# A change to a kernel

A Trainium2 kernel in raw Bass. Each change is traced through the code before it is run; then its result is given, and at the end why.

## The inputs

From the reference program:

~~~python
kernel_name = 'mk_cond_seq_d4_seqx_r8_96ba7b'
~~~

The reference program's inputs, by name, type and shape:

~~~text
x: float32 [16, 128, 128]
itok_B_0_7: int32 [16]
itok_B_6_14: int32 [16]
condB_theta: float32 [16]
condB_phi: float32 [16]
itok_B_0_15: int32 [16]
L0_cond_Wi: float32 [8, 128, 512]
L0_cond_bi: float32 [8, 512]
L0_cond_Wo: float32 [8, 512, 128]
L0_cond_bo: float32 [8, 128]
L0_cond_gamma: float32 [8, 128]
L0_cond_beta: float32 [8, 128]
L1_cond_ln_g: float32 [128]
L1_cond_ln_b: float32 [128]
L1_cond_subj_emb: float32 [32, 64]
L1_cond_hyp_w1: float32 [64, 128]
L1_cond_hyp_b1: float32 [128]
L1_cond_hyp_w2: float32 [128, 128]
L1_cond_hyp_b2: float32 [128]
L1_cond_sty_w1: float32 [128, 64]
L1_cond_sty_b1: float32 [64]
L1_cond_sty_w2: float32 [64, 256]
L1_cond_sty_b2: float32 [256]
L1_cond_router_w: float32 [128, 8]
L1_cond_exp_w1: float32 [8, 128, 512]
L1_cond_exp_b1: float32 [8, 512]
L1_cond_exp_w2: float32 [8, 512, 128]
L1_cond_exp_b2: float32 [8, 128]
L3_cond_down_W: float32 [32, 128]
L3_cond_down_b: float32 [32]
L3_cond_up_W: float32 [128, 32]
L3_cond_up_b: float32 [128]
L3_cond_expert_W: float32 [16, 32, 32]
L3_cond_expert_b: float32 [16, 32]
L3_cond_domain_emb: float32 [16, 32]
L3_cond_ln_gamma: float32 [128]
L3_cond_ln_beta: float32 [128]
~~~

## The kernel

This version passes the check below. Parts that the changes do not touch are left out, as marked.

~~~python
from contextlib import ExitStack
import concourse.bass as bass
from concourse import mybir
F32 = mybir.dt.float32
BF16 = mybir.dt.bfloat16
I32 = mybir.dt.int32
U32 = mybir.dt.uint32
ALU = mybir.AluOpType
ACT = mybir.ActivationFunctionType
AX = mybir.AxisListType
P = 128
ROUND = 12582912.0
TWO_PI_HI = 6.28125
TWO_PI_LO = 0.0019353071795864769
PI = 3.1415925
FAR = 1.0e6
def small_layout(sizes):
    at, cols = {}, 0
    for name, width in sizes:
        at[name] = (cols, width)
        cols += width
    return at, cols
def conditional_layers_kernel(nc, x, ids3, l0_wi, l0_wo, l0_rows, small_in, exp_w1, exp_w2, exp_b2,
                              l3_w, l3_rows, out, small_sizes, subjects):
    NB, S, D = x.shape
    E0, _, FF = l0_wi.shape
    E1 = exp_w1.shape[0]
    at, small_cols = small_layout(small_sizes)
    NS = subjects
    SE, SH, SM = (at[name][1] for name in ("emb", "hyp_w1", "sty_w1"))
    E3, A, _ = l3_w.shape
    FC = FF // P
    GS = 4
    NG = NB // GS
    GW = GS * D
    TOPK = 2
    NROW = NB * S
    BLOCKS = (TOPK * NROW + E1 * (P - 1)) // P
    KT = TOPK * NB
    ACT_HOTS = 12
    WARM_BLOCKS, WARM_L3 = 3, 10
    W0_SLOTS = 6
    WARM_START = 4
    LOOPS = 3
    RING, AHEAD = 8, 7
    EARLY = 2
    LAG = 2
    assert S == P and D == P and GW == 512 and FC * P == 512
    h_dram = nc.dram_tensor("h_rows", (NROW, D), F32, kind="Internal").ap()
    y_dram = nc.dram_tensor("expert_rows", (TOPK * NROW, D), F32, kind="Internal").ap()
    with ExitStack() as ctx:
        def sb(name, shape, dt=F32):
            return ctx.enter_context(nc.sbuf_tensor(name, shape, dt))
        def sem(name):
            return ctx.enter_context(nc.semaphore(name))
        bank = [ctx.enter_context(nc.psum_tensor(f"bank{i}", [P, 512], F32)) for i in range(8)]
        ident = sb("ident", [P, P])
        behind = sb("behind", [P, P], BF16)
        ones_bf = sb("ones_bf", [P, P], BF16)
        ones_row = sb("ones_row", [1, NB])
        warm = sb("warm", [1, NB])
        minus_half = sb("minus_half", [P, 16])
        col_i = sb("col_i", [P, P], I32)
        col_f = sb("col_f", [P, P])
        col_bf = sb("col_bf", [P, P], BF16)
        part_i = sb("part_i", [P, 1], I32)
        part_f = sb("part_f", [P, 1])
        scan_mask = sb("scan_mask", [P, E1, NB])
        ids = sb("ids", [NS, 3, NB], I32)
        ids_f = sb("ids_f", [NS, 3, NB])
        id3_clip = sb("id3_clip", [NS, NB])
        id3_clip_i = sb("id3_clip_i", [1, NB], I32)
        valid = sb("valid", [NS, NB])
        invalid = sb("invalid", [NS, NB])
        pick_subj = sb("pick_subj", [NS, NB])
        pick_l3 = sb("pick_l3", [E3, NB])
        pick_l3_valid = sb("pick_l3_valid", [E3, NB])
        assert small_cols == small_in.shape[1]
        small = sb("small", [P, small_cols])
        col = {name: first for name, (first, _) in at.items()}
        part = lambda name, rows: small[0:rows, at[name][0]:at[name][0] + at[name][1]]
        cols = small
        R_BI, R_B1, R_H1, R_H2, R_S1, R_S2, R_LG, R_LB, R_DB = (
            col[n] for n in ("l0_bi", "exp_b1", "hyp_b1", "hyp_b2", "sty_b1", "sty_b2", "ln_g", "ln_b", "down_b"))
        S_SIGN = col["sign"]
        angle = part("angle", P)
        arg = sb("arg", [P, 2, NB])
        turns = sb("turns", [P, 2, NB])
        trig = sb("trig", [P, 2, NB])
        rot_same = sb("rot_same", [P, NB])
        rot_swap = sb("rot_swap", [P, NB])
        emb_sb = part("emb", NS)
        hw1 = part("hyp_w1", SE)
        hw2 = part("hyp_w2", SH)
        sw1 = part("sty_w1", SH)
        sw2 = part("sty_w2", SM)
        hyp_a = sb("hyp_a", [SE, NB])
        hyp_b = sb("hyp_b", [SH, NB])
        hyp_c = sb("hyp_c", [SH, NB])
        hyp_d = sb("hyp_d", [SM, NB])
        g_pre = sb("g_pre", [P, NB])
        g_abs = sb("g_abs", [P, NB])
        g_exp = sb("g_exp", [P, NB])
        g_ln = sb("g_ln", [P, NB])
        g_pos = sb("g_pos", [P, NB])
        film_g = sb("film_g", [P, NB])
        film_b = sb("film_b", [P, NB])
        g_sq = sb("g_sq", [P, 1])
        rw = part("router_w", P)
        x_sb = sb("x_sb", [P, NB, D])
# ... lines 111 to 134 left out
        blk = sb("blk", [P, E1])
        blk_end = sb("blk_end", [P, E1])
        blk_start = sb("blk_start", [P, E1])
        slot_e = sb("slot_e", [P, TOPK, E1, NB])
        slot = sb("slot", [P, KT])
        blk_of = sb("blk_of", [P, KT])
        in_blk = sb("in_blk", [P, KT])
        hot_in = sb("hot_in", [P, KT, P], BF16)
        hot_blk = sb("hot_blk", [P, KT, 2, BLOCKS], BF16)
        hot_tmp = sb("hot_tmp", [P, KT, BLOCKS], BF16)
        minus_in_blk = sb("minus_in_blk", [P, ACT_HOTS])
        hot_off = sb("hot_off", [P, ACT_HOTS, P])
        blk_of_bf = sb("blk_of_bf", [P, KT], BF16)
        dest = sb("dest", [P, BLOCKS])
        wrap = sb("wrap", [P, BLOCKS])
        src_f = sb("src_f", [P, BLOCKS])
        pad = sb("pad", [P, BLOCKS])
        src_i = sb("src_i", [P, BLOCKS], I32)
        dest_i = sb("dest_i", [P, BLOCKS], I32)
        exp_cmp = sb("exp_cmp", [1, BLOCKS, E1])
        exp_f = sb("exp_f", [1, BLOCKS])
        exp_i = sb("exp_i", [1, BLOCKS], I32)
        soft = sb("soft", [P, NB, 8])
        soft_in = sb("soft_in", [P, NB, 8])
# ... lines 159 to 167 left out
        def of_rows0(size):
            first = taken[0]
            taken[0] += size
            assert taken[0] <= NB * 3 * D
            return flat0[:, first:first + size]
# ... lines 173 to 250 left out
        a_hot = sem("a_hot")
        v_hot = sem("v_hot")
        g_hot = sem("g_hot")
        p_inv = sem("p_inv")
        v_idx = sem("v_idx")
        v_exp = sem("v_exp")
        g_w3 = sem("g_w3")
        p_m3 = sem("p_m3")
# ... lines 259 to 287 left out
            def __init__(self, eng, s):
                self.eng, self.s, self.n = eng, s, 0
            def do(self, ins):
                self.n += 1
                return ins.then_inc(self.s, 1)
            def settle(self):
                self.eng.wait_ge(self.s, self.n)
# ... lines 295 to 303 left out
        def _(sp):
            sp.dma_start(ids[:].rearrange("p k b -> p (k b)"), row(ids3).to_broadcast([NS, 3 * NB])).then_inc(l_ids, 16)
            sp.wait_ge(l_ids, 16)
            for b in range(NB):
# ... lines 308 to 315 left out
                sp.dma_start(rows0[:, b].rearrange("p i d -> p (i d)"),
                             l0_rows[bass.ds(e, 1)].rearrange("o i d -> o (i d)").to_broadcast([P, 3 * D]))\
                    .then_inc(l_rows0[b // GS], 16)
            sp.wait_ge(v_ids, 1)
# ... lines 320 to 322 left out
            for i in range(E1):
                sp.dma_start(w1[:, i, :], exp_w1[i]).then_inc(l_w1, 16)
                sp.dma_start(w2[:, i], exp_w2[i].rearrange("(c p) d -> p c d", p=P)).then_inc(l_w1, 16)
            sp.dma_start(b2_tab[:], exp_b2.rearrange("(o e) d -> o e d", o=1).to_broadcast([P, E1, D]))\
                .then_inc(l_w1, 16)
            sp.wait_ge(v_pro, 7)
# ... lines 329 to 343 left out
        def _(pool):
# ... lines 345 to 358 left out
            pool.wait_ge(k_pool, 10)
            g_.affine_select(out=behind[:], in_=behind[:], compare_op=ALU.is_ge, fill=0.0, base=0,
                             pattern=[[-1, P]], channel_multiplier=1).then_inc(k_pool, 1)
            g_.memset(scan_mask[:, :, 0:1], 0.0).then_inc(k_pool, 1)
# ... lines 363 to 366 left out
            def add_bo(g):
                pool.wait_ge(l_x[g], 16)
                pool.wait_ge(l_rows0[g], 16 * GS)
                if g >= 2:
                    pool.wait_ge(p_sum, g - 1)
                bs = slice(GS * g, GS * (g + 1))
                g_.tensor_tensor(x_bo[:, g % 2], x_sb[:, bs, :], rows0[:, bs, 0, :], ALU.add).then_inc(g_xbo, 1)
            turn = [0]
            def power(kind):
                turn[0] += 1
                pool.wait_ge(v_var, turn[0])
                g_.tensor_tensor(rstd[:, kind, :], veps[:, kind, :], minus_half[:, 0:GS], ALU.pow)\
                    .then_inc(g_rstd, 1)
            def scale_shift(g):
                pool.wait_ge(v_z0, g + 1)
                bs = slice(GS * g, GS * (g + 1))
                ch.do(g_.tensor_tensor(zg[:, g % 2], z0[:, g % 2], rows0[:, bs, 1, :], ALU.mult))
                ch.settle()
                g_.tensor_tensor(x1[:, bs, :], zg[:, g % 2], rows0[:, bs, 2, :], ALU.add).then_inc(g_x1, 1)
# ... lines 386 to 395 left out
            pool.wait_ge(v_ids, 1)
            over_a = lambda v: v[0:A, :].rearrange("p (b o) -> p b o", o=1).to_broadcast([A, NB, A])
            ch.do(g_.tensor_tensor(w3v[:], w3[:], over_a(valid), ALU.mult))
            ch.do(g_.tensor_tensor(eye3[:], eye3[:], over_a(invalid), ALU.mult))
# ... lines 400 to 402 left out
            pool.wait_ge(v_tmp, 1)
            g_.tensor_tensor(hot_blk[:, :, 1, :], hot_tmp[:],
                             col_bf[:, 1:KT + 1].rearrange("p (j o) -> p j o", o=1).to_broadcast([P, KT, BLOCKS]),
                             ALU.mult).then_inc(g_hot, 1)
            pool.wait_ge(v_idx, 1)
            for i in range(2):
                pool.wait_ge(st_h[i], 16 * NG // 2)
            def gather(n):
                if n >= RING:
                    pool.wait_ge(p_gT, n - RING + 1)
                g_.indirect_dma_start(got[:, n % RING, :], None, h_dram,
                                      bass.IndirectOffsetOnAxis(ap=src_i[:, n:n + 1], axis=0))\
                    .then_inc(gat[n % RING], 16)
            def scatter(n):
                if n == 0:
                    pool.wait_ge(v_idx, 2)
                pool.wait_ge(v_y, n + 1)
                g_.indirect_dma_start(y_dram, bass.IndirectOffsetOnAxis(ap=dest_i[:, n:n + 1], axis=0),
                                      y_blk[:, n % 4, :], None,
                                      bounds_check=TOPK * NROW - 1, oob_is_err=False)\
                    .then_inc(sca[n % 4], 16)
# ... lines 424 to 429 left out
            def power3(g):
                pool.wait_ge(v_var3, g + 1)
                g_.tensor_tensor(rs3[:, g % 2, :], ve3[:, g % 2, :], minus_half[:, 0:GS], ALU.pow)\
                    .then_inc(g_rstd3, 1)
            def shift3(g):
                if g == 1:
                    pool.wait_ge(v_zg3, 1)
                else:
                    pool.wait_ge(a_z3, g + 1)
                    ch.do(g_.tensor_tensor(zg3[:, g % 2], z3[:, g % 2],
                                           g3.rearrange("p (o d) -> p o d", o=1).to_broadcast([P, GS, D]), ALU.mult))
                    ch.settle()
                if g >= 2:
                    pool.wait_ge(s_out[g % 2], 16 * (g // 2))
                g_.tensor_tensor(o3[:, g % 2], zg3[:, g % 2],
                                 be3.rearrange("p (o d) -> p o d", o=1).to_broadcast([P, GS, D]), ALU.add)\
                    .then_inc(g_o3, 1)
            pool.wait_ge(l_rows3, 16)
# ... lines 448 to 453 left out
        def _(act):
            a_ = nc.scalar
            def store_rows(g):
                act.wait_ge(p_rt, g + 1)
                if g >= 2:
                    act.wait_ge(st_h[g % 2], 16 * (g // 2))
                a_.activation(h_row[:, g % 2], bank[7][:], ACT.Copy).then_inc(a_hrow, 1)
                act.wait_ge(a_hrow, g + 1)
                act.dma_start(h_dram.rearrange("(t p) d -> p t d", p=P)[:, GS * g:GS * (g + 1), :], h_row[:, g % 2])\
                    .then_inc(st_h[g % 2], 16)
            def load_x(g):
                act.dma_start(x_sb[:, GS * g:GS * (g + 1), :],
                              x[GS * g:GS * (g + 1)].rearrange("b s d -> s b d")).then_inc(l_x[g], 16)
# ... lines 467 to 470 left out
            def evac_xT(g):
                act.wait_ge(p_xT, g + 1)
                if g >= 2:
                    act.wait_ge(p_up, GS * (g - 1))
                a_.activation(xT[:, g % 2, :], bank[0][:], ACT.Copy).then_inc(a_xT, 1)
            def film_h(g):
                act.wait_ge(v_film, g + 1)
                if g >= 2:
                    act.wait_ge(p_rt, g - 1)
                for k in range(GS):
                    a_.activation(hT[:, g % 2, k * P:(k + 1) * P], bank[5][:, k * P:(k + 1) * P],
                                  ACT.Identity, bias=film[:, g % 2, 1, k:k + 1],
                                  scale=film[:, g % 2, 0, k:k + 1]).then_inc(a_hT, 1)
# ... lines 484 to 487 left out
            for b in range(NB):
# ... lines 489 to 496 left out
                g, k = divmod(b, GS)
                if k == 1 and g + 1 < NG:
                    evac_xT(g + 1)
                if k == 2 and g + 2 < NG:
                    load_x(g + 2)
                if b == GS + 3:
                    act.dma_start(rows3[:].rearrange("p i d -> p (i d)"),
                                  row(l3_rows.rearrange("i d -> (i d)")).to_broadcast([P, 3 * D]))\
                        .then_inc(l_rows3, 16)
                if b == GS + 3:
# ... lines 507 to 509 left out
                    a_.activation(g_ln[:], g_exp[:], ACT.Ln, bias=1.0).then_inc(a_soft, 1)
                if k == 0 and g >= 3:
                    film_h(g - 3)
                if k == 2 and g >= 3:
                    store_rows(g - 3)
            act.wait_ge(v_arg, 1)
# ... lines 516 to 519 left out
            act.wait_ge(v_min, 1)
            for j in range(ACT_HOTS):
                last = a_.activation(hot_off[:, j, :], col_f[:], ACT.Abs, bias=minus_in_blk[:, j:j + 1])
            last.then_inc(a_off, 1)
            act.wait_ge(a_off, 1)
            a_.activation(hot_in[:, KT - ACT_HOTS:KT, :], hot_off[:], ACT.Relu, bias=1.0, scale=-1.0)\
                .then_inc(a_hot, 1)
            for i in range(4):
# ... lines 528 to 531 left out
            def hidden(turn, k):
                n = turn * RING + k
                e = act.value_load(exp_i[0:1, bass.ds(n, 1)], min_val=0, max_val=E1 - 1)
                act.wait_ge(p_u, n + 1)
                if k >= 2:
                    act.wait_ge(p_y, n - 1)
                for c in range(FC):
                    last = a_.activation(hid[:, k % 2, c, :], bank[k % 2][:, c * P:(c + 1) * P], ACT.Relu,
                                         bias=cols[:, bass.ds(e * FC + (R_B1 + c), 1)])
                last.then_inc(a_hid, 1)
            act.wait_ge(v_exp, 1)
            for k in range(RING):
                hidden(0, k)
# ... lines 545 to 554 left out
            def evac_uT(g):
                act.wait_ge(p_uT, g + 1)
                if g >= 2:
                    act.wait_ge(p_res3, g - 1)
                a_.activation(uT[:, g % 2, :], bank[g % 2][:], ACT.Copy).then_inc(a_uT, 1)
            def gelu3(g):
                act.wait_ge(p_dn3, g + 1)
                if g >= 2:
                    act.wait_ge(p_up3, g - 1)
                a_.activation(a3[0:A, g % 2, :], bank[2 + g % 2][0:A, :], ACT.Gelu,
                              bias=cols[0:A, R_DB:R_DB + 1]).then_inc(a_gelu3, 1)
            def norm3(g):
                act.wait_ge(v_nmr3, g + 1)
                if g >= 2:
                    act.wait_ge(g_o3, g - 1)
                for k in range(GS if g < NG - 1 else GS // 2):
                    last = a_.activation(z3[:, g % 2, k, :], bank[4 + g][:, k * P:(k + 1) * P], ACT.Identity,
                                         bias=nmr3[:, g % 2, k:k + 1], scale=rs3[:, g % 2, k:k + 1])
                last.then_inc(a_z3, 1)
# ... lines 574 to 582 left out
        def _(pe):
            t_ = nc.tensor
            def mm(out_, lhsT, rhs, start=True, stop=True):
                return t_.matmul(out_, lhsT, rhs, start=start, stop=stop)
            def x_transposes(g):
                pe.wait_ge(l_x[g], 16)
                if g >= 1:
                    pe.wait_ge(a_xT, g)
                for k in range(GS):
                    last = t_.transpose(bank[0][:, k * P:(k + 1) * P], x_sb[:, GS * g + k, :], ident[:])
                last.then_inc(p_xT, 1)
            def keep_warm(n, rhs):
                for _ in range(n):
                    mm(bank[6][:, 0:rhs.shape[1]], ident[:], rhs).then_inc(p_warm, 1)
# ... lines 597 to 617 left out
            def up(b):
                pe.wait_ge(a_xT, b // GS + 1)
                pe.wait_ge(l_w0[b % W0_SLOTS], 32 * (b // W0_SLOTS + 1))
                if b >= 2:
                    pe.wait_ge(a_gelu, b - 1)
                for c in range(FC):
                    last = mm(bank[1 + b % 2][:, c * P:(c + 1) * P], wi[:, b % W0_SLOTS, c * P:(c + 1) * P],
                              xT[:, (b // GS) % 2, (b % GS) * P:(b % GS + 1) * P])
                last.then_inc(p_up, 1)
            def down(b):
                g, k = divmod(b, GS)
                pe.wait_ge(a_gelu, b + 1)
                if k == 0 and g >= 2:
                    pe.wait_ge(v_z0, g - 1)
                for c in range(FC):
                    last = mm(bank[3 + g % 2][:, k * P:(k + 1) * P], act0[:, b % 2, c, :], wo[:, b % W0_SLOTS, c, :],
                              start=(k == 0 and c == 0), stop=False)
                last.then_inc(p_down, 1)
                if k == GS - 1:
                    pe.wait_ge(g_xbo, g + 1)
                    mm(bank[3 + g % 2][:], ident[:], x_bo[:, g % 2].rearrange("p k d -> p (k d)"), start=False)\
                        .then_inc(p_sum, 1)
            def z_transposes(g):
                if g >= 1:
                    pe.wait_ge(a_hT, GS * g)
                else:
                    pe.wait_ge(v_pro, 6)
                for k in range(GS):
                    pe.wait_ge(v_z1, GS * g + k + 1)
                    last = t_.transpose(bank[5][:, k * P:(k + 1) * P], z1[:, g % 2, k, :], ident[:])
                last.then_inc(p_zT, 1)
            def route(g):
                if g >= 1:
                    pe.wait_ge(a_hrow, g)
                    pe.wait_ge(v_top, g)
                else:
                    pe.wait_ge(v_pro, 6)
                for k in range(GS):
                    pe.wait_ge(a_hT, GS * g + k + 1)
                    last = mm(bank[6][:, k * E1:(k + 1) * E1], hT[:, g % 2, k * P:(k + 1) * P], rw)
                last.then_inc(p_logit, 1)
                for k in range(GS):
                    last = t_.transpose(bank[7][:, k * P:(k + 1) * P], hT[:, g % 2, k * P:(k + 1) * P], ident[:])
                last.then_inc(p_rt, 1)
            hypernetwork(0)
            keep_warm(WARM_START, ident[:])
            for b in range(NB):
                g, k = divmod(b, GS)
                if k == 1 and g + 1 < NG:
                    x_transposes(g + 1)
                up(b)
                if b < 4:
                    hypernetwork(b + 1)
                if b >= 1:
                    down(b - 1)
                if k == 1 and g >= 3:
                    route(g - 3)
                if k == 1 and g >= 2:
                    z_transposes(g - 2)
            down(NB - 1)
            def l3_matrix(b):
                last = mm(bank[1 + b // GS][0:A, (b % GS) * D:(b % GS + 1) * D], w3v[:, b, :], uwT)
                if b % GS == GS - 1:
                    last.then_inc(p_m3, 1)
            pe.wait_ge(v_pro, 6)
            pe.wait_ge(a_xT, NG)
            pe.wait_ge(l_rows3, 16)
            mm(q_bias3, c3[:], uwT, stop=False)
            mm(q_bias3, ones_row[:], ub, start=False).then_inc(p_pro, 1)
            route(NG - 3)
            z_transposes(NG - 2)
            route(NG - 2)
            z_transposes(NG - 1)
            pe.wait_ge(g_w3, 1)
            pe.wait_ge(v_z0, NG)
            for b in range(NB // 4):
                l3_matrix(b)
            route(NG - 1)
            pe.wait_ge(v_top, NG)
            mm(bank[6][:, 128:256], behind[:], both[:].rearrange("p e t -> p (e t)"))
            mm(bank[6][:, 256:384], ones_bf[:], both[:].rearrange("p e t -> p (e t)")).then_inc(p_rank, 1)
            for b in range(NB // 4, NB):
                l3_matrix(b)
            pe.wait_ge(v_hot, 1)
            pe.wait_ge(g_hot, 1)
            pe.wait_ge(v_pro, 7)
            for j in range(KT):
                if j == KT - ACT_HOTS:
                    pe.wait_ge(a_hot, 1)
                if j % 4 == 0 and j < KT - ACT_HOTS:
                    pe.wait_ge(v_hot, j // 4 + 2)
                last = mm(bank[5][:, 0:2 * BLOCKS], hot_in[:, j, :],
                          hot_blk[:, j].rearrange("p a n -> p (a n)"), start=(j == 0), stop=(j == KT - 1))
            last.then_inc(p_inv, 1)
            pe.wait_ge(l_w1, 16 * (2 * E1 + 1))
            keep_warm(WARM_BLOCKS, w1[:, 0, :])
            pe.wait_ge(a_m3, 4)
            pe.wait_ge(v_idx, 1)
            pe.wait_ge(a_hrow, NG)
            def rows_T(turn, k):
                pe.wait_ge(gat[k % RING], 16 * (turn + (k // RING + 1)))
                if k >= 2:
                    pe.wait_ge(v_gT, turn * RING + (k - 1))
                t_.transpose(bank[6 + k % 2][:, 0:P], got[:, k % RING, :], ident[:]).then_inc(p_gT, 1)
            def blk_up(turn, k):
                n = turn * RING + k
                pe.wait_ge(v_gT, n + 1)
                pe.wait_ge(v_w1, n + 1)
                if k >= 2:
                    pe.wait_ge(a_hid, n - 1)
                for c in range(FC):
                    last = mm(bank[k % 2][:, c * P:(c + 1) * P], w1_now[:, k % 2, c * P:(c + 1) * P],
                              gotT[:, k % 2, :])
                last.then_inc(p_u, 1)
            def blk_down(turn, k, e):
                n = turn * RING + k
                pe.wait_ge(a_hid, n + 1)
                if k >= 2:
                    pe.wait_ge(v_y, n - 1)
                for c in range(FC):
                    last = mm(bank[4 + k % 2][:, 0:D], hid[:, k % 2, c, :],
                              w2[:, bass.ds(e, 1), c, :].rearrange("p o d -> p (o d)"),
                              start=(c == 0), stop=(c == FC - 1))
                last.then_inc(p_y, 1)
            def blk_step(turn, k):
                if k >= LAG + EARLY:
                    e = pe.value_load(exp_i[0:1, bass.ds(turn * RING + (k - LAG), 1)], min_val=0, max_val=E1 - 1)
                if k < BLOCKS:
                    blk_up(turn, k)
                if k + 1 < BLOCKS:
                    rows_T(turn, k + 1)
                if 1 <= k <= EARLY:
                    blk_down(0, k - 1, pe.value_load(exp_i[0:1, k - 1:k], min_val=0, max_val=E1 - 1))
                elif k >= LAG + EARLY:
                    blk_down(turn, k - LAG, e)
            rows_T(0, 0)
            for k in range(RING):
                blk_step(0, k)
            with pe.Fori(0, LOOPS) as turn:
                for k in range(RING, 2 * RING):
                    blk_step(turn, k)
            for k in range((LOOPS + 1) * RING, BLOCKS + LAG):
                blk_step(0, k)
            keep_warm(WARM_L3, w1[:, 0, :])
            def l3_T(g):
                pe.wait_ge(v_u3, GS * (g + 1))
                if g >= 2:
                    pe.wait_ge(a_uT, g - 1)
                for k in range(GS):
                    last = t_.transpose(bank[g % 2][:, k * P:(k + 1) * P], u_b[:, g % 2, k, :], ident[:])
                last.then_inc(p_uT, 1)
            def l3_down(g):
                pe.wait_ge(a_uT, g + 1)
                if g >= 2:
                    pe.wait_ge(a_gelu3, g - 1)
                for k in range(GS):
                    last = mm(bank[2 + g % 2][0:A, k * P:(k + 1) * P], dw_rot[:, GS * g + k, :],
                              uT[:, g % 2, k * P:(k + 1) * P])
                last.then_inc(p_dn3, 1)
            def l3_residual(g):
                for k in range(GS):
                    ks = slice(k * P, (k + 1) * P)
                    last = mm(bank[4 + g][:, ks], uT[:, g % 2, ks], rot[:, GS * g + k, :],
                              start=(k == 0), stop=False)
                last.then_inc(p_res3, 1)
            def l3_up(g):
                pe.wait_ge(a_gelu3, g + 1)
                for k in range(GS):
                    ks = slice(k * P, (k + 1) * P)
                    last = mm(bank[4 + g][:, ks], a3[:, g % 2, ks], m3[:, GS * g + k, :], start=False,
                              stop=(k == GS - 1))
                last.then_inc(p_up3, 1)
# ... lines 790 to 800 left out
        def _(dve):
# ... lines 802 to 804 left out
            dve.wait_ge(k_pool, 4)
            v_.tensor_copy(col_f[:], col_i[:]).then_inc(k_dve, 1)
            v_.tensor_copy(col_bf[:], col_i[:]).then_inc(k_dve, 1)
            v_.tensor_copy(part_f[:], part_i[:]).then_inc(k_dve, 1)
            dve.wait_ge(l_ids, 16)
            do(v_.tensor_copy(ids_f[:], ids[:]))
            settle()
            dve.wait_ge(k_dve, 3)
            do(v_.tensor_scalar(id3_clip[:], ids_f[:, 2, :], 0.0, float(E3 - 1), ALU.max, ALU.min))
            do(v_.tensor_scalar(invalid[:], ids_f[:, 2, :], 0.0, None, ALU.is_ge))
            do(v_.tensor_scalar(pick_subj[:], ids_f[:, 1, :], part_f[0:NS, 0:1], None, ALU.is_equal))
            do(v_.tensor_scalar(pick_l3_valid[:], ids_f[0:E3, 2, :], part_f[0:E3, 0:1], None, ALU.is_equal))
            settle()
            do(v_.tensor_copy(id3_clip_i[:], id3_clip[0:1, :]))
            do(v_.tensor_scalar(pick_l3[:], id3_clip[0:E3, :], part_f[0:E3, 0:1], None, ALU.is_equal))
            do(v_.scalar_tensor_tensor(out=valid[:], in0=ids_f[:, 2, :], scalar=float(E3), in1=invalid[:],
                                       op0=ALU.is_lt, op1=ALU.mult))
            settle()
            v_.tensor_scalar(invalid[:], valid[:], -1.0, 1.0, ALU.mult, ALU.add).then_inc(v_ids, 1)
            dve.wait_ge(l_small, 16)
            do(v_.tensor_copy(arg[:, 0, :], angle))
            do(v_.tensor_scalar(arg[:, 1, :], angle, 1.5707963267948966, None, ALU.add))
            settle()
            do(v_.tensor_scalar(turns[:], arg[:], 0.15915494309189535, ROUND, ALU.mult, ALU.add))
            settle()
            do(v_.tensor_scalar(turns[:], turns[:], -ROUND, None, ALU.add))
            settle()
            do(v_.scalar_tensor_tensor(out=arg[:], in0=turns[:], scalar=-TWO_PI_HI, in1=arg[:],
# ... lines 833 to 836 left out
            settle()
            v_.tensor_scalar(arg[:], arg[:], PI, -PI, ALU.min, ALU.max).then_inc(v_arg, 1)
            dve.wait_ge(p_pro, 1)
            v_.tensor_copy(hyp_a[:], q_se[0:SE]).then_inc(v_pro, 1)
            dve.wait_ge(p_pro, 2)
            v_.tensor_scalar(hyp_b[:], q_h1, cols[:, R_H1:R_H1 + 1], 0.0, ALU.add, ALU.max).then_inc(v_pro, 1)
            dve.wait_ge(p_pro, 3)
            v_.tensor_scalar(hyp_c[:], q_h2, cols[:, R_H2:R_H2 + 1], None, ALU.add).then_inc(v_pro, 1)
            dve.wait_ge(p_pro, 4)
            v_.tensor_scalar(hyp_d[:], q_s1[0:SM], cols[0:SM, R_S1:R_S1 + 1], 0.0, ALU.add, ALU.max)\
                .then_inc(v_pro, 1)
            dve.wait_ge(p_pro, 5)
            do(v_.tensor_scalar(g_pre[:], q_ga, cols[:, R_S2:R_S2 + 1], None, ALU.add))
            v_.tensor_scalar(film_b[:], q_be, cols[:, R_S2 + 1:R_S2 + 2], None, ALU.add).then_inc(v_pro, 1)
            settle()
            v_.scalar_tensor_tensor(out=g_abs[:], in0=g_pre[:], scalar=-1.0, in1=g_pre[:],
# ... lines 853 to 858 left out
            def film_gain():
                dve.wait_ge(a_soft, 1)
                do(v_.tensor_tensor(film_g[:], g_pos[:], g_ln[:], ALU.add))
                settle()
            def stats(kind, src):
                for k in range(GS):
                    do(v_.bn_stats(st[:, kind, k, :], src(k)))
                settle()
                for k in range(GS):
                    do(v_.bn_aggr(mv[:, kind, k, :], st[:, kind, k, :]))
                settle()
            def l0_stats(g):
                dve.wait_ge(p_sum, g + 1)
                stats(0, lambda k: bank[3 + g % 2][:, k * P:(k + 1) * P])
                v_.tensor_scalar(veps[:, 0, :], mv[:, 0, :, 1], 1e-12, None, ALU.add).then_inc(v_var, 1)
            turns_of_power = [(0, 0), (1, 0)]
            for g in range(1, NG):
                turns_of_power += [(0, g), (2, g - 1), (1, g)]
            turns_of_power.append((2, NG - 1))
            def normalise(dst, src, kind, g):
                dve.wait_ge(g_rstd, turns_of_power.index((kind, g)) + 1)
                return [v_.tensor_scalar(dst[:, k, :], src(k), mv[:, kind, k, 0:1], rstd[:, kind, k:k + 1],
                                         ALU.subtract, ALU.mult) for k in range(GS)]
            def l0_norm(g):
                if g >= 2:
                    dve.wait_ge(g_x1, g - 1)
                normalise(z0[:, g % 2], lambda k: bank[3 + g % 2][:, k * P:(k + 1) * P], 0, g)[-1].then_inc(v_z0, 1)
            def l1_stats(g):
                dve.wait_ge(g_x1, g + 1)
                stats(1, lambda k: x1[:, GS * g + k, :])
                v_.tensor_scalar(veps[:, 1, :], mv[:, 1, :, 1], 1e-5, None, ALU.add).then_inc(v_var, 1)
            def l1_norm(g):
                if g >= 2:
                    dve.wait_ge(p_zT, g - 1)
                for ins in normalise(z1[:, g % 2], lambda k: x1[:, GS * g + k, :], 1, g):
                    ins.then_inc(v_z1, 1)
            g_col, b_col = cols[:, R_LG:R_LG + 1], cols[:, R_LB:R_LB + 1]
            def row_stats(g):
                dve.wait_ge(p_zT, g + 1)
                stats(2, lambda k: bank[5][:, k * P:(k + 1) * P])
                v_.tensor_scalar(veps[:, 2, :], mv[:, 2, :, 1], g_sq[:], 1e-8, ALU.mult, ALU.add)\
                    .then_inc(v_var, 1)
                if g >= 2:
                    dve.wait_ge(a_hT, GS * (g - 1))
                f = film[:, g % 2]
                do(v_.tensor_scalar(f[:, 2, :], mv[:, 2, :, 0], g_col, b_col, ALU.mult, ALU.add))
                settle()
                do(v_.tensor_scalar(f[:, 3, :], f[:, 2, :], -1.0, b_col, ALU.mult, ALU.add))
            def film_factors(g):
                dve.wait_ge(g_rstd, turns_of_power.index((2, g)) + 1)
                bs = slice(GS * g, GS * (g + 1))
                f = film[:, g % 2]
                do(v_.tensor_tensor(f[:, 4, :], rstd[:, 2, :], film_g[:, bs], ALU.mult))
                settle()
                do(v_.tensor_scalar(f[:, 0, :], f[:, 4, :], g_col, None, ALU.mult))
                do(v_.tensor_tensor(f[:, 5, :], f[:, 4, :], f[:, 3, :], ALU.mult))
                settle()
                v_.tensor_tensor(f[:, 1, :], f[:, 5, :], film_b[:, bs], ALU.add).then_inc(v_film, 1)
            def top2(g):
# ... lines 918 to 925 left out
                for c in range(TOPK):
                    do(v_.tensor_tensor(pick[:, c, :, ts],
                                        col_f[:, 0:E1].rearrange("p (e o) -> p e o", o=1).to_broadcast([P, E1, GS]),
                                        top_i[:, :, c].rearrange("p (o t) -> p o t", o=1).to_broadcast([P, E1, GS]),
                                        ALU.is_equal))
                settle()
                v_.tensor_tensor(both[:, :, ts], pick[:, 0, :, ts], pick[:, 1, :, ts], ALU.add).then_inc(v_top, 1)
            for g in range(NG):
                l0_stats(g)
                if g >= 1:
                    l1_norm(g - 1)
                l0_norm(g)
                if g >= 1:
                    row_stats(g - 1)
                if g == 1:
                    film_gain()
                if g >= 2:
                    top2(g - 2)
                if g >= 1:
                    film_factors(g - 1)
                l1_stats(g)
            l1_norm(NG - 1)
            row_stats(NG - 1)
            film_factors(NG - 1)
            top2(NG - 2)
            dve.wait_ge(p_pro, 7)
            v_.tensor_copy(bias3[:], q_bias3).then_inc(v_pro, 1)
            top2(NG - 1)
            dve.wait_ge(p_rank, 1)
            flat = lambda t: t[:].rearrange("p e t -> p (e t)")
            do(v_.tensor_tensor_scan(flat(run), flat(scan_mask), bank[6][:, 256:384], 0.0, ALU.mult, ALU.add))
            settle()
            do(v_.tensor_scalar(blk[:], run[:, :, NB - 1], float(P - 1) - (P - 1) / 2, 1.0 / P, ALU.add, ALU.mult))
            do(v_.tensor_tensor(flat(pos), flat(run), bank[6][:, 128:256], ALU.add))
            settle()
            do(v_.tensor_scalar(blk[:], blk[:], ROUND, -ROUND, ALU.add, ALU.add))
            settle()
            do(v_.tensor_tensor_scan(blk_end[:], scan_mask[:, :, 1], blk[:], 0.0, ALU.mult, ALU.add))
            settle()
            do(v_.tensor_tensor(blk_start[:], blk_end[:], blk[:], ALU.subtract))
            settle()
            do(v_.scalar_tensor_tensor(out=pos[:], in0=blk_start[:].rearrange("p (e o) -> p e o", o=1)
                                       .to_broadcast([P, E1, NB]), scalar=float(P), in1=pos[:],
                                       op0=ALU.mult, op1=ALU.add))
            settle()
            do(v_.tensor_tensor(slot_e[:].rearrange("p k e t -> p k (e t)"),
                                pick[:].rearrange("p k e t -> p k (e t)"),
                                pos[:].rearrange("p (o e) t -> p o (e t)", o=1).to_broadcast([P, TOPK, E1 * NB]),
                                ALU.mult))
            settle()
            do(v_.tensor_reduce(slot[:].rearrange("p (k t) -> p k t", k=TOPK),
                                slot_e[:].rearrange("p k e t -> p k t e"), AX.X, ALU.add))
            settle()
            do(v_.tensor_scalar(blk_of[:], slot[:], -(P - 1) / 2, 1.0 / P, ALU.add, ALU.mult))
            settle()
            do(v_.tensor_scalar(blk_of[:], blk_of[:], ROUND, -ROUND, ALU.add, ALU.add))
            settle()
            do(v_.scalar_tensor_tensor(out=in_blk[:], in0=blk_of[:], scalar=-float(P), in1=slot[:],
                                       op0=ALU.mult, op1=ALU.add))
            do(v_.tensor_copy(blk_of_bf[:], blk_of[:]))
            settle()
            v_.tensor_scalar(minus_in_blk[:], in_blk[:, KT - ACT_HOTS:KT], -1.0, None, ALU.mult).then_inc(v_min, 1)
            settle()
            v_.tensor_tensor(hot_tmp[:], col_bf[:, 0:BLOCKS].rearrange("p (o n) -> p o n", o=1)
                                .to_broadcast([P, KT, BLOCKS]),
                                blk_of_bf[:].rearrange("p (j o) -> p j o", o=1).to_broadcast([P, KT, BLOCKS]),
                                ALU.is_equal).then_inc(v_tmp, 1)
            dve.wait_ge(v_tmp, 1)
            v_.tensor_scalar(hot_blk[:, :, 0, :], hot_tmp[:], part_f[:], None, ALU.mult).then_inc(v_hot, 1)
            for j in range(KT - ACT_HOTS):
                last = v_.tensor_scalar(hot_in[:, j, :], col_bf[:], in_blk[:, j:j + 1], None, ALU.is_equal)
                if j % 4 == 3:
                    last.then_inc(v_hot, 1)
            do(v_.tensor_tensor(exp_cmp[:], col_f[0:1, 0:BLOCKS].rearrange("p (n o) -> p n o", o=1)
                                .to_broadcast([1, BLOCKS, E1]),
                                blk_end[0:1, :].rearrange("p (o e) -> p o e", o=1).to_broadcast([1, BLOCKS, E1]),
                                ALU.is_ge))
            settle()
            do(v_.tensor_reduce(exp_f[:], exp_cmp[:], AX.X, ALU.add))
            settle()
            v_.tensor_scalar(exp_i[:], exp_f[:], float(E1 - 1), None, ALU.min).then_inc(v_exp, 1)
            dve.wait_ge(p_inv, 1)
            do(v_.tensor_copy(wrap[:], bank[5][:, 0:BLOCKS]))
            settle()
            do(v_.scalar_tensor_tensor(out=dest[:], in0=bank[5][:, BLOCKS:2 * BLOCKS], scalar=float(P),
                                       in1=wrap[:], op0=ALU.mult, op1=ALU.add))
            settle()
            do(v_.tensor_scalar(wrap[:], dest[:], float(NROW + P), -float(NROW), ALU.is_ge, ALU.mult))
            do(v_.tensor_scalar(pad[:], dest[:], float(P), FAR, ALU.is_lt, ALU.mult))
            settle()
            do(v_.scalar_tensor_tensor(out=src_f[:], in0=dest[:], scalar=-float(P), in1=wrap[:],
                                       op0=ALU.add, op1=ALU.add))
            settle()
            v_.tensor_scalar(src_i[:], src_f[:], 0.0, None, ALU.max).then_inc(v_idx, 1)
            v_.scalar_tensor_tensor(out=dest_i[:], in0=dest[:], scalar=-float(P), in1=pad[:],
                                    op0=ALU.add, op1=ALU.add).then_inc(v_idx, 1)
            v_.tensor_tensor(soft_in[:], top_v[:], top_v[:, :, 0:1].to_broadcast([P, NB, 8]), ALU.subtract)\
                .then_inc(v_smax, 1)
            def gate_values():
                dve.wait_ge(a_sexp, 1)
                do(v_.tensor_reduce(soft_s[:, 0, :], soft[:], AX.X, ALU.add))
                settle()
                do(v_.reciprocal(soft_s[:, 1, :], soft_s[:, 0, :]))
                settle()
                do(v_.tensor_tensor(soft[:], soft[:], soft_s[:, 1, :].rearrange("p (t o) -> p t o", o=1)
                                    .to_broadcast([P, NB, 8]), ALU.mult))
                settle()
                do(v_.tensor_tensor(soft_s[:, 2, :], soft[:, :, 0], soft[:, :, 1], ALU.add))
                settle()
                do(v_.reciprocal(soft_s[:, 3, :], soft_s[:, 2, :]))
                settle()
                for c in range(TOPK):
                    last = v_.tensor_tensor(gates[:, c, :], soft[:, :, c], soft_s[:, 3, :], ALU.mult)
                    if c == 0:
                        do(last)
                last.then_inc(v_gate, 1)
            swapped = lambda ap: ap.rearrange("p (q j) -> p q j", j=2)[:, :, ::-1]
            paired = lambda ap: ap.rearrange("p (q j) -> p q j", j=2)
            def rotation(b):
                dve.wait_ge(v_rot, b + 1)
                v_.tensor_scalar(rot_diag, ident[:], rot_same[:, b:b + 1], None, ALU.mult).then_inc(v_diag, 1)
                dve.wait_ge(v_diag, b + 1)
                v_.scalar_tensor_tensor(out=paired(rot[:, b, :]), in0=swapped(ident[:]),
                                        scalar=rot_swap[:, b:b + 1], in1=paired(rot_diag),
                                        op0=ALU.mult, op1=ALU.add).then_inc(v_rot, 1)
            def rotation_factors():
                dve.wait_ge(a_trig, 1)
                do(v_.tensor_copy(rot_same[:], trig[:, 1, :]))
                v_.tensor_scalar(rot_swap[:], trig[:, 0, :], small[:, S_SIGN:S_SIGN + 1], None, ALU.mult)\
                    .then_inc(v_rot, 1)
                settle()
                dve.wait_ge(v_rot, 1)
            def down_rotated(step):
                over_b = lambda t: t.rearrange("p (o a) -> p o a", o=1).to_broadcast([P, NB, A])
                over_a_ = lambda t: t[:].rearrange("p (b o) -> p b o", o=1).to_broadcast([P, NB, A])
                if step == 0:
                    do(v_.tensor_tensor(dw_rot, over_b(dwT), over_a_(rot_same), ALU.mult))
                if step == 1:
                    do(v_.tensor_tensor(dw_tmp, over_b(dwT_sw), over_a_(rot_swap), ALU.mult))
                if step == 2:
                    settle()
                    do(v_.tensor_tensor(dw_rot, dw_rot, dw_tmp, ALU.add))
            expert = {}
            def load_expert(n):
                expert[n] = dve.value_load(exp_i[0:1, n:n + 1], min_val=0, max_val=E1 - 1)
            def rows_T(n):
                dve.wait_ge(p_gT, n + 1)
                if n >= 2:
                    dve.wait_ge(p_u, n - 1)
                v_.tensor_copy(gotT[:, n % 2, :], bank[6 + n % 2][:, 0:P]).then_inc(v_gT, 1)
            def stage_w1(n):
                if n >= 2:
                    dve.wait_ge(p_u, n - 1)
                v_.tensor_copy(w1_now[:, n % 2, :], w1[:, bass.ds(expert[n], 1), :].rearrange("p o f -> p (o f)"))\
                    .then_inc(v_w1, 1)
            def add_b2(n):
                dve.wait_ge(p_y, n + 1)
                if n >= 4:
                    dve.wait_ge(sca[n % 4], 16 * (n // 4))
                v_.tensor_tensor(y_blk[:, n % 4, :], bank[4 + n % 2][:, 0:D],
                                 b2_tab[:, bass.ds(expert.pop(n), 1), :].rearrange("p o d -> p (o d)"), ALU.add)\
                    .then_inc(v_y, 1)
            dve.wait_ge(l_w1, 16 * (2 * E1 + 1))
            load_expert(0)
            load_expert(1)
            gate_values()
            stage_w1(0)
            rows_T(0)
            for k in range(BLOCKS + LAG):
                if k + 1 < BLOCKS:
                    stage_w1(k + 1)
                    rows_T(k + 1)
                if k + 2 < BLOCKS:
                    load_expert(k + 2)
                if 1 <= k <= EARLY:
                    add_b2(k - 1)
                elif k >= LAG + EARLY:
                    add_b2(k - LAG)
                if k == 3:
                    rotation_factors()
                elif 4 <= k < 7:
                    down_rotated(k - 4)
                elif RING <= k < RING + NB:
                    rotation(k - RING)
            def combine(g):
                dve.wait_ge(l_y[g], 32)
                for k in range(GS):
                    t = GS * g + k
                    do(v_.scalar_tensor_tensor(out=u_a[:, g % 2, k, :], in0=y_in[:, g, 0, k, :],
                                               scalar=gates[:, 0, t:t + 1], in1=x1[:, t, :],
                                               op0=ALU.mult, op1=ALU.add))
                settle()
                if g >= 2:
                    dve.wait_ge(p_uT, g - 1)
                for k in range(GS):
                    t = GS * g + k
                    v_.scalar_tensor_tensor(out=u_b[:, g % 2, k, :], in0=y_in[:, g, 1, k, :],
                                            scalar=gates[:, 1, t:t + 1], in1=u_a[:, g % 2, k, :],
                                            op0=ALU.mult, op1=ALU.add).then_inc(v_u3, 1)
            def stats3(g):
                dve.wait_ge(p_up3, g + 1)
                for k in range(GS):
                    do(v_.bn_stats(st3[:, k, :], bank[4 + g][:, k * P:(k + 1) * P]))
                settle()
                for k in range(GS):
                    do(v_.bn_aggr(mv3[:, g % 2, k, :], st3[:, k, :]))
                settle()
                v_.tensor_scalar(ve3[:, g % 2, :], mv3[:, g % 2, :, 1], 1e-5, None, ALU.add).then_inc(v_var3, 1)
            def shift_of_norm3(g):
                dve.wait_ge(g_rstd3, g + 1)
                if g >= 2:
                    dve.wait_ge(a_z3, g - 1)
                v_.scalar_tensor_tensor(out=nmr3[:, g % 2, :], in0=mv3[:, g % 2, :, 0], scalar=-1.0,
                                        in1=rs3[:, g % 2, :], op0=ALU.mult, op1=ALU.mult).then_inc(v_nmr3, 1)
            def scale3():
                g = 1
                dve.wait_ge(a_z3, g + 1)
                v_.tensor_tensor(zg3[:, g % 2], z3[:, g % 2],
                                 g3.rearrange("p (o d) -> p o d", o=1).to_broadcast([P, GS, D]), ALU.mult)\
                    .then_inc(v_zg3, 1)
            def last_scale_shift():
                g = NG - 1
                over_k = lambda v: v.rearrange("p (o d) -> p o d", o=1).to_broadcast([P, GS, D])
                dve.wait_ge(g_o3, g - 1)
                dve.wait_ge(a_z3, g + 1)
                for k in range(GS // 2, GS):
                    do(v_.tensor_scalar(z3[:, g % 2, k, :], bank[4 + g][:, k * P:(k + 1) * P],
                                        rs3[:, g % 2, k:k + 1], nmr3[:, g % 2, k:k + 1], ALU.mult, ALU.add))
                settle()
                do(v_.tensor_tensor(zg3[:, g % 2], z3[:, g % 2], over_k(g3), ALU.mult))
                settle()
                dve.wait_ge(s_out[g % 2], 16 * (g // 2))
                v_.tensor_tensor(o3[:, g % 2], zg3[:, g % 2], over_k(be3), ALU.add).then_inc(v_o3, 1)
            dve.wait_ge(l_rows3, 16)
# ... lines 1160 to 1172 left out
def kernel(**inputs):
# ... lines 1174 to 1179 left out
    def columns(v):
        v = v.reshape(-1, min(v.shape[-1], P))
        return _np.pad(v.T, ((0, P - v.shape[1]), (0, 0)))
    def down(m):
        return _np.pad(m, ((0, P - m.shape[0]), (0, 0)))
# ... lines 1185 to 1187 left out
    small = [
        ("angle", _np.tile(_np.stack([th, th, ph, ph]), (d // 4, 1))),
        ("sign", _np.tile(_np.array([[-1.0], [1.0]], _np.float32), (d // 2, 1))),
# ... lines 1191 to 1226 left out
    for name, v in laid_out:
        v = _np.ascontiguousarray(v)
        arrays[f"in_{name}"] = v
        args.append(nc.dram_tensor(f"in_{name}", v.shape, _mybir.dt.from_np(v.dtype), kind="ExternalInput").ap())
    args.append(nc.dram_tensor("out_dram", a["x"].shape, _mybir.dt.float32, kind="ExternalOutput").ap())
# ... lines 1232 to 1236 left out
~~~

## The check

Each version is built for the chip and then run in the instruction-level simulator with its race detector on. The run must end, and the outputs must be finite and agree with the reference within bounds. A version can fail by a data race, a semaphore race, a deadlock, NaN or inf, wrong values, a read of memory that it has not written, or a refusal by the build. The simulator fills memory that was never written with NaN and refuses most reads of bytes that still belong to an earlier tile. The race detector takes semaphore waits and drains, with what follows from them, as order. Queue order serves between TensorE's matmuls and transposes, except in the row-tile case below; on another engine it does not order a compute instruction's write after an earlier compute instruction's read, whatever the distance. It also counts as data races, when nothing orders them, two engines on one PSUM bank and 32-partition quadrant, reads included; two matmuls from different row tiles of one tiling mode into one bank and quadrant; and two Pool instructions in which different Q7 cores both read or both write the same 16 partitions, the cores being counted from each operand's start partition. A wait on an engine's compute instruction covers its earlier compute instructions. Most reads of SBUF or PSUM bytes last written under another tensor's name are refused, padding included.

## Change 1, to the kernel above

~~~diff
--- before.py
+++ after.py
@@ -37,7 +37,7 @@
     NROW = NB * S
     BLOCKS = (TOPK * NROW + E1 * (P - 1)) // P
     KT = TOPK * NB
-    ACT_HOTS = 12
+    ACT_HOTS = 13
     WARM_BLOCKS, WARM_L3 = 3, 10
     W0_SLOTS = 6
     WARM_START = 4
@@ -701,19 +701,21 @@
             pe.wait_ge(v_hot, 1)
             pe.wait_ge(g_hot, 1)
             pe.wait_ge(v_pro, 7)
-            for j in range(KT):
-                if j == KT - ACT_HOTS:
+            order = list(range(KT - ACT_HOTS, KT)) + list(range(KT - ACT_HOTS))
+            for j in order:
+                if j == order[0]:
                     pe.wait_ge(a_hot, 1)
                 if j % 4 == 0 and j < KT - ACT_HOTS:
                     pe.wait_ge(v_hot, j // 4 + 2)
                 last = mm(bank[5][:, 0:2 * BLOCKS], hot_in[:, j, :],
-                          hot_blk[:, j].rearrange("p a n -> p (a n)"), start=(j == 0), stop=(j == KT - 1))
+                          hot_blk[:, j].rearrange("p a n -> p (a n)"), start=(j == order[0]), stop=(j == order[-1]))
             last.then_inc(p_inv, 1)
             pe.wait_ge(l_w1, 16 * (2 * E1 + 1))
             keep_warm(WARM_BLOCKS, w1[:, 0, :])
             pe.wait_ge(a_m3, 4)
             pe.wait_ge(v_idx, 1)
             pe.wait_ge(a_hrow, NG)
+            pe.wait_ge(v_exp, 1)
             def rows_T(turn, k):
                 pe.wait_ge(gat[k % RING], 16 * (turn + (k // RING + 1)))
                 if k >= 2:
@@ -996,6 +998,21 @@
                 last = v_.tensor_scalar(hot_in[:, j, :], col_bf[:], in_blk[:, j:j + 1], None, ALU.is_equal)
                 if j % 4 == 3:
                     last.then_inc(v_hot, 1)
+            dve.wait_ge(p_inv, 1)
+            do(v_.tensor_copy(wrap[:], bank[5][:, 0:BLOCKS]))
+            settle()
+            do(v_.scalar_tensor_tensor(out=dest[:], in0=bank[5][:, BLOCKS:2 * BLOCKS], scalar=float(P),
+                                       in1=wrap[:], op0=ALU.mult, op1=ALU.add))
+            settle()
+            do(v_.tensor_scalar(wrap[:], dest[:], float(NROW + P), -float(NROW), ALU.is_ge, ALU.mult))
+            do(v_.tensor_scalar(pad[:], dest[:], float(P), FAR, ALU.is_lt, ALU.mult))
+            settle()
+            do(v_.scalar_tensor_tensor(out=src_f[:], in0=dest[:], scalar=-float(P), in1=wrap[:],
+                                       op0=ALU.add, op1=ALU.add))
+            settle()
+            v_.tensor_scalar(src_i[:], src_f[:], 0.0, None, ALU.max).then_inc(v_idx, 1)
+            v_.scalar_tensor_tensor(out=dest_i[:], in0=dest[:], scalar=-float(P), in1=pad[:],
+                                    op0=ALU.add, op1=ALU.add).then_inc(v_idx, 1)
             do(v_.tensor_tensor(exp_cmp[:], col_f[0:1, 0:BLOCKS].rearrange("p (n o) -> p n o", o=1)
                                 .to_broadcast([1, BLOCKS, E1]),
                                 blk_end[0:1, :].rearrange("p (o e) -> p o e", o=1).to_broadcast([1, BLOCKS, E1]),
@@ -1004,21 +1021,6 @@
             do(v_.tensor_reduce(exp_f[:], exp_cmp[:], AX.X, ALU.add))
             settle()
             v_.tensor_scalar(exp_i[:], exp_f[:], float(E1 - 1), None, ALU.min).then_inc(v_exp, 1)
-            dve.wait_ge(p_inv, 1)
-            do(v_.tensor_copy(wrap[:], bank[5][:, 0:BLOCKS]))
-            settle()
-            do(v_.scalar_tensor_tensor(out=dest[:], in0=bank[5][:, BLOCKS:2 * BLOCKS], scalar=float(P),
-                                       in1=wrap[:], op0=ALU.mult, op1=ALU.add))
-            settle()
-            do(v_.tensor_scalar(wrap[:], dest[:], float(NROW + P), -float(NROW), ALU.is_ge, ALU.mult))
-            do(v_.tensor_scalar(pad[:], dest[:], float(P), FAR, ALU.is_lt, ALU.mult))
-            settle()
-            do(v_.scalar_tensor_tensor(out=src_f[:], in0=dest[:], scalar=-float(P), in1=wrap[:],
-                                       op0=ALU.add, op1=ALU.add))
-            settle()
-            v_.tensor_scalar(src_i[:], src_f[:], 0.0, None, ALU.max).then_inc(v_idx, 1)
-            v_.scalar_tensor_tensor(out=dest_i[:], in0=dest[:], scalar=-float(P), in1=pad[:],
-                                    op0=ALU.add, op1=ALU.add).then_inc(v_idx, 1)
             v_.tensor_tensor(soft_in[:], top_v[:], top_v[:, :, 0:1].to_broadcast([P, NB, 8]), ALU.subtract)\
                 .then_inc(v_smax, 1)
             def gate_values():
~~~

### Trace

1. Hunks, in order.
   - `ACT_HOTS` goes 12 to 13: shapes of `minus_in_blk` and `hot_off`, the split of `hot_in` between ScalarE and VectorE, and the PE conditions on `j`.
   - PE loop: the order becomes the ScalarE columns first, then the VectorE columns; `start`, `stop` and the `a_hot` wait follow `order`. It uses `hot_in`, `hot_blk`, bank 5, `v_hot`, `p_inv`.
   - PE gains `pe.wait_ge(v_exp, 1)` before the expert rows.
   - VectorE: the block reading bank 5 and writing `wrap`, `dest`, `pad`, `src_f`, `src_i`, `dest_i` moves ahead of the `exp_cmp`/`exp_f`/`exp_i` block; the old copy goes.

2. Sizes. `bank[6][:, 128:256]` takes `both` flattened, so E1*NB = 128. `l3_residual` uses `bank[4 + g]` within eight banks, and `(LOOPS + 1) * RING` = 32 must fit under BLOCKS. NB = 16 and E1 = 8 give NG = 4, KT = 32, BLOCKS = (4096 + 1016) // 128 = 39, which agrees. KT - ACT_HOTS goes from 20 to 19.

3. Space: `hot_off` grows by 128 fp32, 512 bytes per partition, and `minus_in_blk` by 4. The total cannot be formed from the printed lines; the growth is small.

4. Does every column of `hot_in` still have a writer? VectorE loops j = 0..18. ScalarE loops 13 times into `hot_off[:, 0..12]`, then writes `hot_in[:, 19:32]`. `minus_in_blk` takes `in_blk[:, 19:32]`, 13 wide. 19 + 13 = 32, with no overlap and no gap.

5. Accumulation in bank 5: `order` is 19..31 then 0..18. `start` is true at j = 19 only, `stop` at j = 18. The first issued matmul clears the written bits and the other 31 add. Width 2*39 = 78 columns fits the bank. The sum does not depend on order, so the values stand.

6. Are the ScalarE columns ordered? j = 19 waits `a_hot` 1, incremented by the Relu that writes all 13. ScalarE gets there from `v_min`, incremented before `hot_tmp`, so it does not depend on this PE loop. These thirteen matmuls can issue.

7. The VectorE columns: how many increments does `v_hot` receive? `hot_blk[:, :, 0, :]` gives 1. In the loop `if j % 4 == 3: last.then_inc(v_hot, 1)` over j = 0..18 fires at 3, 7, 11 and 15: values 2, 3, 4, 5. Before the change j = 19 gave the fifth, value 6. Now j = 19 is not in the loop.

8. What does PE ask for? `if j % 4 == 0 and j < KT - ACT_HOTS: pe.wait_ge(v_hot, j // 4 + 2)`.
   - j = 0: at least 2, met after column 3.
   - j = 8: at least 4, met after column 11.
   - j = 12: at least 5, met after column 15.
   - j = 16: 16 < 19, so at least 6. The highest value reached is 5.
   The columns 16, 17, 18 form a partial group with a wait and no increment.

9. Could another increment lift `v_hot` to 6? The printed VectorE code has only those two sites, and the Pool and ScalarE hot parts signal on `g_hot` and `a_hot`. In the old code the last wait of 6 guards exactly columns 16..19, matching 1 + 5 increments. No printed line supplies a sixth now.

10. What stands behind that wait? PE stops before matmul j = 16, so `last.then_inc(p_inv, 1)` is never reached. VectorE after column 18 stops at `dve.wait_ge(p_inv, 1)`. `v_idx` and `v_exp` then never rise; Pool waits on `v_idx` before its gathers, and ScalarE waits `v_exp` in front of `hidden`. Nothing left can raise `v_hot`.

11. The moved VectorE block: it reads bank 5 after `p_inv`, and `dest` before `wrap` is rewritten, each with `settle()`. `blk_end`, read by `exp_cmp`, was settled long before. `src_i` and `dest_i` keep their `v_idx` order. The move would hold by itself.

12. The added `v_exp` wait on PE: `exp_i` is now written after `v_idx` rises, and that wait orders `pe.value_load(exp_i...)` after the write. The increment needs only `p_inv`, issued earlier on PE, so this wait makes no cycle of its own.

13. Weighing: earlier waits up to j = 12 are met, with no data race or bad operand in the printed changed lines before the stop. The missing sixth `v_hot` increment is certain on every schedule, so the forecast is a hang, with PE at `v_hot` 6 and VectorE at `p_inv` 1.

Verdict before the run: it deadlocks (chance of passing: 2 in 100).

### Result

The version deadlocked.

~~~text
DeadlockException: Deadlock detected!
simulate(): machine quiescent with 35 timeline(s) still parked — deadlock:
  core 0 I-1806: parked on SemWait { wait: SyncWait { sync_type: semaphore, id: 173, ant_name: Some("v_smax"), wait_mode: sem_ge_imm, wait_value: Some(1), wait_reg: None }, receive_overhead_ns: 8 }
  core 0 I-3262: parked on SemWait { wait: SyncWait { sync_type: semaphore, id: 165, ant_name: Some("v_hot"), wait_mode: sem_ge_imm, wait_value: Some(6), wait_reg: None }, receive_overhead_ns: 29 }
  core 0 I-4956: parked on SemWait { wait: SyncWait { sync_type: semaphore, id: 167, ant_name: Some("p_inv"), wait_mode: sem_ge_imm, wait_value: Some(1), wait_reg: None }, receive_overhead_ns: 7 }
[cut]
~~~

## Trying a fix

Steps 7 and 8 found it: I-3262 waits for `v_hot` 6, which nothing supplies; I-4956 waits for `p_inv` 1 (message cut). Column 18 must increment. The move also took the settles between `exp_i` and `load_expert(0)` away; VectorE needs a `v_exp` wait there.

~~~diff
--- before.py
+++ after.py
@@ -997,5 +997,5 @@
             for j in range(KT - ACT_HOTS):
                 last = v_.tensor_scalar(hot_in[:, j, :], col_bf[:], in_blk[:, j:j + 1], None, ALU.is_equal)
-                if j % 4 == 3:
+                if j % 4 == 3 or j == KT - ACT_HOTS - 1:
                     last.then_inc(v_hot, 1)
             dve.wait_ge(p_inv, 1)
@@ -1089,4 +1089,5 @@
                     .then_inc(v_y, 1)
             dve.wait_ge(l_w1, 16 * (2 * E1 + 1))
+            dve.wait_ge(v_exp, 1)
             load_expert(0)
             load_expert(1)
~~~

`v_hot` now rises once for `hot_blk` and at columns 3, 7, 11, 15 and 18, so it reaches 6 after column 18, which covers columns 16 to 18. The `v_exp` wait stands after its own increment on VectorE, so it adds no cycle, and it orders `value_load` after the write of `exp_i`. What remains is the growth of `hot_off` against a space total that the printed lines do not give, and any left-out reader that relied on the old block order. Chance of passing: 90 in 100.

The patched version passed the check.

The run confirms that the two hunks together remove the deadlock and pass, though the patched version was not run on a chip; no run tested the `v_exp` hunk alone. The patch cures the fault and gives up nothing of the change. "Column 18 must increment" is too strong: an increment on a later VectorE compute instruction before `dve.wait_ge(p_inv, 1)` would serve too.

## Why change 1 failed

The rule comes from the code: a `wait_ge` passes only if the increments that can come before it add up to at least its value. With `ACT_HOTS` at 12, VectorE built 20 columns, five whole groups of four, and column 19 gave the increment that the last wait needed. A chip would hang as well: the Trainium skill's page on debugging hangs names unsatisfiable semaphore waits as a usual cause.

The trace in hindsight. The forecast was right. Steps 7 and 8 decided it, and step 10 followed the stop to `p_inv`.

Step 11 is false at "The move would hold by itself". The `exp_i` write is now followed on VectorE only by `soft_in` and the `l_w1` wait before `load_expert(0)` reads `exp_i`. In the passing kernel the `settle()` calls of the block that used to follow covered that write. Step 12 looked at PE's read alone. The deadlock comes first, and the patched version already holds the `v_exp` wait, so no run shows this read without it.

To carry over. When a constant that splits a loop changes, recount the increments that fire once per group of trips against each wait, partial last group included. When a block moves ahead of another, check which later read its waits used to cover.
